# A change to a kernel

A Trainium2 kernel in raw Bass. Each change is traced through the code before it is run; then its result is given, and at the end why.

## The inputs

The reference program's inputs, by name, type and shape:

~~~text
L0_attn_x: float32 [4, 1024, 256]
L0_attn_Wc_down: float32 [256, 128]
L0_attn_Wq_up: float32 [128, 256]
L0_attn_Wkv_up: float32 [128, 32]
L0_attn_Wc_proj: float32 [256, 256]
L0_ffn_centroids: float32 [8, 256]
L0_ffn_ln_g: float32 [8, 256]
L0_ffn_ln_b: float32 [8, 256]
L0_ffn_W1: float32 [8, 256, 1024]
L0_ffn_b1: float32 [8, 1024]
L0_ffn_W2: float32 [8, 1024, 256]
L0_ffn_b2: float32 [8, 256]
~~~

## The kernel

This version passes the check below. Parts that the changes do not touch are left out, as marked.

~~~python
from contextlib import ExitStack
import concourse.bass as bass
import concourse.mybir as mybir
F32 = mybir.dt.float32
BF16 = mybir.dt.bfloat16
I32 = mybir.dt.int32
U32 = mybir.dt.uint32
ALU = mybir.AluOpType
ACT = mybir.ActivationFunctionType
AX = mybir.AxisListType.X
ds = bass.ds
P = 128
B, T, D = 4, 1024, 256
NTOK = B * T
NT = NTOK // P
TB = T // P
NH, HD = 16, 16
LAT = D // 2
GH = 4
NG = NH // GH
NQ = 512
QC = T // NQ
DC = D // P
EPS = 1e-5
SCALE = 1.0 / HD ** 0.5
LOWEST = -3.0e38
E, F = 8, 1024
FC = F // P
NPAR = 2 * DC + FC
NS = NT + E - 1
QPART = (0, 0, 0, 1, 1, 2)
KPART = (0, 1, 2, 0, 1, 0)
NR = len(QPART) * HD
KR = NR + 3
NB = B * NG
LATE = E - 2
QT = 4
RX = 4
OBT = 8
STEPS = [(c, j, max(0, j - c * (NQ // P)) * P) for c in range(QC) for j in range((c + 1) * (NQ // P))]
DIAG = [s for s, (c, j, off) in enumerate(STEPS) if j >= c * (NQ // P)]
LAST = len(STEPS) - 1
C0 = NQ // P - 1
PER = [max(1, NQ // (NQ - off) // 2 * 2) if NQ - off <= NQ // 2 else 1 for _, _, off in STEPS]
UNITS = [[tuple(range(h, h + per)) for h in range(0, GH, per)] for per in PER]
UNIT_AT = [sum(len(u) for u in UNITS[:s]) for s in range(len(STEPS) + 1)]
NU = UNIT_AT[-1]
RB = 4
RING = 4
STB = 3
SUMS = {0: (10,), 1: (11,), 3: (0,), 4: (1, 2), 5: (3,), 7: (4,), 8: (5,), 9: (6,), 10: (7,), 11: (8, 9)}
def unit_of(bank, s):
    w = NQ - STEPS[s][2]
    return bank[:, 0:PER[s] * w].rearrange("p (h q) -> p h q", h=PER[s])
BW = NQ // P
MS = GH * BW
def max_units(c):
    rows = [(h, i) for h in range(GH) for i in range(c * BW, (c + 1) * BW)]
    whole = [(h, i, k, NQ, (k + 1) * BW == i + 1) for h, i in rows for k in range((i + 1) // BW)]
    rests = [(h, i, (i + 1) // BW, (i + 1) % BW * P, True) for h, i in rows if (i + 1) % BW]
    pairs = []
    while rests:
        one = rests.pop(0)
        mate = next(k for k, two in enumerate(rests) if two[3] == NQ - one[3])
        pairs.append([one, rests.pop(mate)])
    return [[m] for m in whole] + pairs
SETS = [max_units(c) for c in range(QC)]
MAXES = SETS[0] + SETS[1]
NM = len(MAXES)
SET_FIRST = [0, len(SETS[0])]
SET_LAST = [len(SETS[0]) - 1, NM - 1]
M_STEPS = 4
FIRST = ("q00", "k", "q01", "q10", "q11")
FIRST_AT = {2: ("q00",), 3: ("k", "q01"), 4: ("q10", "q11")}
PIECES = {"q00": (0, 2), "q01": (0, 6), "k": (1, 3), "q10": (2, 2), "q11": (2, 6)}
ORDER = list(PIECES)
VALUES_AT = (1, 8)
KEYS_AT = (1, 9)
def piece_no(b, name):
    return (b - 1) * len(ORDER) + ORDER.index(name)
def rows_of(name):
    return 2 * QC * HD if name == "k" else P
LEAD = 38
EARLY = 22
MLAT = 5
def schedule():
    cols = [0.0]
    for n in range(NB):
        for s, (_, _, off) in enumerate(STEPS):
            for heads in UNITS[s]:
                cols.append(cols[-1] + len(heads) * (NQ - off) / NQ)
    c0 = cols[UNIT_AT[C0 + 1]]
    def reached(x):
        return EARLY + x * (c0 + LEAD - EARLY) / c0 if x < c0 else x + LEAD
    marks = []
    for r in range(NB):
        for n in range(NM):
            marks.append((NM * r + n, ("max", r, n)))
        for c in range(QC):
            marks.append((NM * r + SET_LAST[c] + MLAT + 0.5, ("m", r, c)))
    marks.append((SET_LAST[0] + 0.3, ("values", 0, None)))
    for b in range(1, B):
        for name, (g, s) in PIECES.items():
            marks.append((reached(cols[NU * (NG * (b - 1) + g) + UNIT_AT[s]]) + 0.2, ("piece", b, name)))
        g, s = VALUES_AT
        marks.append((reached(cols[NU * (NG * (b - 1) + g) + UNIT_AT[s]]) + 0.2, ("values", b, None)))
    marks.sort(key=lambda m: m[0])
    events = [e for _, e in marks]
    at = [sum(v < reached(x) for v, _ in marks) for x in cols]
    return events, at
EVENTS, EVENT_AT = schedule()
FOLD_AT = 6
DONE = []
for event in range(len(EVENTS)):
    if EVENTS[event][0] != "piece":
        DONE.append(event)
    if event and EVENTS[event - 1][0] == "piece":
        DONE.append(event - 1)
DONE_AT = [DONE.index(event) + 1 for event in range(len(EVENTS))]
def beyond(t, start):
    return not isinstance(t, int) or t > start
def inside(t, end):
    return not isinstance(t, int) or t < end
def past(eng, sem, n):
    if beyond(n, 0):
        eng.wait_ge(sem, n)
def alone(eng, spare):
    eng.sem_inc(spare, 1)
def build(nc, x, Wc_down, Wq_up, Wkv_up, Wc_proj, centroids, ln_g, ln_b, W1, b1, W2, b2, out):
    nc.disable_value_cache = True
    with ExitStack() as ctx:
        sb = lambda name, shape, dt=F32: ctx.enter_context(nc.sbuf_tensor(name, shape, dt))
        sem = lambda name: ctx.enter_context(nc.semaphore(name))
        x1_rows = nc.dram_tensor("x1_rows", (NTOK, D), F32, kind="Internal").ap()
        W1s = sb("W1s", [P, DC, E * F])
        ident = sb("ident", [P, P])
        identb = sb("identb", [P, P], BF16)
        eps = sb("eps", [P, 1])
        IDX = sb("IDX", [P, NS], I32)
        EX = sb("EX", [P, NS], I32)
# ... lines 141 to 145 left out
        Y = sb("Y", [P, NT * D])
        LT = sb("LT", [P, NTOK])
        LX = sb("LX", [P, NT, E])
# ... lines 149 to 152 left out
        PT = sb("PT", [P, NPAR, E])
# ... lines 154 to 156 left out
        G = thirds[0:E, 0:NPAR * P]
# ... lines 158 to 168 left out
def load_w2(sp, W2s, w2_v, w2_in, e):
    sp.dma_start(W2s[:, e, :].rearrange("p (c d) -> p c d", c=FC), w2_v[e]).then_inc(w2_in, 16)
def gather_first(pool, Y, x1_rows, IDX, first_x, t):
    pool.indirect_dma_start(out=Y[:, t * D:(t + 1) * D], out_offset=None, in_=x1_rows[:, :],
                            in_offset=bass.IndirectOffsetOnAxis(ap=IDX[:, t:t + 1], axis=0),
                            bounds_check=NTOK - 1, oob_is_err=False).then_inc(first_x[t], 16)
def rows_in(LT, k):
    return LT[:, k * QT * D:(k + 1) * QT * D].rearrange("p (i d) -> p i d", d=D)
def attention(nc, eps, eps2, spare, xv, Wc_down, Wq_up, Wkv_up, Wc_proj, centroids, ident, identb, Y, W1s, w1_v, w1_in,
# ... lines 178 to 180 left out
    with ExitStack() as ctx:
        sb = lambda name, shape, dt=F32: ctx.enter_context(nc.sbuf_tensor(name, shape, dt))
        sem = lambda name: ctx.enter_context(nc.semaphore(name))
        psum = lambda name, shape, dt=F32: ctx.enter_context(nc.psum_tensor(name, shape, dt))
# ... lines 185 to 187 left out
        Q = W2s[:, 0:4, :].rearrange("p e f -> p (e f)").bitcast(BF16)\
            .rearrange("p (g c h q) -> p g c h q", g=NG, c=QC, h=GH)
        room_kv = sb("room_kv", [P, 4 * NQ])
        K = [room_kv[:, k * T // 2:(k + 1) * T // 2].bitcast(BF16) for k in range(2)]
        V = [room_kv[:, T + k * 2 * TB * HD:T + (k + 1) * 2 * TB * HD].rearrange("p (j d u) -> p j d u", j=TB, u=2)
# ... lines 193 to 197 left out
        MP = [sb(f"MP{k}", [P, QC + 1, MS]) for k in range(2)]
        mx = sb("mx", [P, MS])
        mr = sb("mr", [P, 2, MS])
        NMX = [sb(f"NMX{c}", [P, 3, MS], BF16) for c in range(QC)]
        MT = [sb(f"MT{c}", [3 * MS, P], BF16) for c in range(QC)]
# ... lines 203 to 210 left out
        def parts(name):
            if name == "k":
                return [t[:, :] for t in (K1, K2, K3)]
            c = int(name[-1])
            return [t[:, int(name[1]), c * NQ:(c + 1) * NQ] for t in (T1, T2, T3)]
        def weights(name):
            half = 2 * int(name[1])
            return WqT[:, half:half + 2, :, :].rearrange("p g d h -> p (g d h)")
        def piece(pe, b, name, bank):
            if name == "k":
                for c in range(QC):
                    last = pe.matmul(bank[2 * c * HD:2 * (c + 1) * HD, :], Wkv[:, :],
                                     LT[:, b * T + c * NQ:b * T + (c + 1) * NQ], start=True, stop=True)
                return last
            c = int(name[-1])
            return pe.matmul(bank, weights(name), LT[:, b * T + c * NQ:b * T + (c + 1) * NQ], start=True, stop=True)
        def send_keys(sp, b, part):
            for r in range(len(KPART)):
                for c in range(QC):
                    if KPART[r] == part:
                        sp.dma_start(K[b % 2][r * HD:(r + 1) * HD, c * NQ:(c + 1) * NQ],
                                     (K1, K2, K3)[part][2 * c * HD:(2 * c + 1) * HD, :]).then_inc(k_in, 16)
        def send_queries(sp, g, part):
            half, quarter = divmod(g, 2)
            rows = slice(quarter * GH * HD, (quarter + 1) * GH * HD)
            for r in range(len(QPART)):
                for c in range(QC):
                    if QPART[r] == part:
                        sp.dma_start(Q[r * HD:(r + 1) * HD, g, c, :, :].rearrange("d h q -> d (h q)"),
                                     (T1, T2, T3)[part][rows, half, c * NQ:(c + 1) * NQ]).then_inc(q_in[g], 16)
        bank = psum("bank", [P, 8, NQ])
        W = QT * D
        X = Y
        XN = [W1s[:, 0, (2 + k) * F:(3 + k) * F].rearrange("p (i d) -> p i d", i=QT) for k in range(2)]
        XT = [W1s[:, c, e * F:(e + 1) * F].rearrange("p (c t) -> p c t", c=DC) for c, e in ((1, 2), (1, 3), (0, 5))]
        Wd = W1s[:, 0, 4 * F:4 * F + DC * LAT].rearrange("p (c n) -> p c n", c=DC)
        LC = W1s[:, 0, 4 * F + D:4 * F + D + NQ]
        Cn = W1s[0:E, 0, 4 * F + D + NQ:5 * F]
        SD = sb("SD", [P, NT])
        CT = sb("CT", [P, DC, 2 * HD])
# ... lines 251 to 287 left out
        HT = QT - 1
        def x_of(t, i):
            return X[:, t * W + i * D:t * W + (i + 1) * D]
        def normalise(eng, t, i):
            return eng.tensor_scalar(XN[t % 2][:, i, :], x_of(t, i), mv[t % 3][:, i, 0:1], rs[t % 3][:, i:i + 1],
                                     ALU.subtract, ALU.mult)
        def spot(name):
            i = FIRST.index(name)
            return i, room[i % 2][0:rows_of(name), :], left[i][0:rows_of(name), :]
# ... lines 297 to 305 left out
            def made(name, part):
                sp.wait_ge((first1, first2, first3)[part], FIRST.index(name) + 1)
# ... lines 308 to 329 left out
            def third(name):
                i, _, rest = spot(name)
                pool.wait_ge(first2, i + 1)
                pool.tensor_tensor(parts(name)[2], rest, parts(name)[1], ALU.subtract).then_inc(first3, 1)
# ... lines 334 to 350 left out
        def x_logits(dve, b):
            dve.wait_ge(lx_folded, b + 1)
            tiles = slice(b * TB, (b + 1) * TB)
            dve.tensor_tensor(LX[:, tiles, :].rearrange("p (h i) e -> p h i e", h=2),
                              lxp[b][:, 0:TB * E].rearrange("p (i h e) -> p h i e", i=QT, h=2),
                              SD[:, tiles].rearrange("p (h i) -> p h i", h=2).unsqueeze(3)
                              .broadcast_to([P, 2, QT, E]), ALU.mult).then_inc(lx_done, 1)
# ... lines 358 to 360 left out
            def statistics(t, k):
                dve.wait_ge(x_in[t], 16)
                for i in range(QT):
                    last = dve.bn_stats(st[k][:, i, :], x_of(t, i))
                last.then_inc(stats, 1)
                dve.wait_ge(stats, t + 1)
                past(dve, xn_dve, HT * (t - 2))
                past(dve, xn_pool, (QT - HT) * (t - 2))
                for i in range(QT):
                    last = dve.bn_aggr(mv[k][:, i, :], st[k][:, i, :])
                last.then_inc(aggr, 1)
            def inverse(t, k):
                dve.wait_ge(sd_ready, t + 1)
                past(dve, xn_pool, (QT - HT) * (t - 2))
                dve.reciprocal(rs[k][:, :], SD[:, t * QT:(t + 1) * QT]).then_inc(rstd, 1)
            def centre():
                dve.wait_ge(c_in, 16)
                dve.tensor_reduce(cm[0:E, 0:1], Cn, AX, ALU.add).then_inc(c_step, 1)
                dve.wait_ge(c_step, 1)
                dve.tensor_scalar(cm[0:E, 1:2], cm[0:E, 0:1], -1.0 / D, None, ALU.mult).then_inc(c_step, 1)
                dve.wait_ge(c_step, 2)
                dve.tensor_scalar(Cn, Cn, cm[0:E, 1:2], None, ALU.add).then_inc(c_step, 1)
            def remainder(name):
                i, bank, rest = spot(name)
                dve.wait_ge(first1, i + 1)
                dve.tensor_tensor(rest, bank, parts(name)[0], ALU.subtract).then_inc(first_left, 1)
# ... lines 387 to 405 left out
        def down(pe, t):
            pe.wait_ge(xt_copied, t + 1)
            past(pe, lt_copied, t)
            for c in range(DC):
                mm = pe.matmul(ltp, Wd[:, c, :], XT[t % 3][:, c, :], start=c == 0, stop=c == DC - 1)
            mm.then_inc(lt_ready, 1)
        def x_parts(pe, b):
            pe.wait_ge(c_copied, 1)
            if 0 < b < B - 1:
                pe.wait_ge(lx_done, b)
            for h in range(2):
                for c in range(DC):
                    at = 32 * (2 * h + c)
                    mm = pe.matmul(lxp[b][at:at + 32, :], CT[:, c, :], XT[(2 * b + h) % 3][:, c, :], start=True, stop=True)
            mm.then_inc(lx_ready, 1)
        def x_fold(pe, b):
            pe.wait_ge(folds, 3)
            pe.wait_ge(lx_copied, b + 1)
            for i in range(QT):
                mm = pe.matmul(lxp[b][:, 2 * E * i:2 * E * (i + 1)], LC[:, i * P:(i + 1) * P],
                               fold[:, :, :].rearrange("p h e -> p (h e)"), start=True, stop=True)
            mm.then_inc(lx_folded, 1)
        def norm_tensor(pe):
# ... lines 429 to 432 left out
            for t in range(N1):
# ... lines 434 to 453 left out
                for name in FIRST_AT.get(t, ()):
# ... lines 455 to 458 left out
                    past(pe, first_left, i - 1)
                    piece(pe, 0, name, bank).then_inc(first_ready, 1)
        def norm_scalar(act):
            act.wait_ge(eps_set, 1)
            act.activation(root_eps[:, :], eps[:, :], ACT.Sqrt)
            def root(t, k):
                act.wait_ge(aggr, t + 1)
                act.activation(SD[:, t * QT:(t + 1) * QT], mv[k][:, :, 1], ACT.Sqrt, bias=eps[:, :]).then_inc(sd_ready, 1)
            def x_copy(b):
                act.wait_ge(lx_ready, b + 1)
                act.activation(LC, lxp[b], ACT.Copy).then_inc(lx_copied, 1)
            def latent(t, k):
                act.wait_ge(lt_ready, t + 1)
                act.activation(LT[:, t * (QT * P):(t + 1) * (QT * P)], ltp, ACT.Copy).then_inc(lt_copied, 1)
            def second(name):
                i, _, rest = spot(name)
                act.wait_ge(first_left, i + 1)
                act.activation(parts(name)[1], rest, ACT.Copy).then_inc(first2, 1)
# ... lines 477 to 500 left out
        PR = [W2s[:, 4 + k, :].rearrange("p (h q) -> p h q", h=GH) for k in range(RB - 1)]
        late = [W1s[:, c, LATE * F:E * F].rearrange("p (h q) -> p h q", h=GH) for c in range(DC)]
        PR.append(late[0])
        OS, DEN = [late[1][:, c, :] for c in range(QC)], [late[1][:, QC + c, :] for c in range(QC)]
        RC = [sb(f"RC{c}", [P, 2 * GH * NQ // P]) for c in range(QC)]
        den_rows = nc.dram_tensor("den_rows", (QC, 2 * GH, NQ), F32, kind="Internal").ap()
        YT = Y[:, :].rearrange("p (c t) -> p c t", c=DC)
        ST = [bank[:, k, :] for k in range(STB)]
        OB = bank[:, STB, :]
# ... lines 510 to 532 left out
        NQD = NT // QT
        rows = [rows_in(LT, k) for k in range(RX)]
        YC = Y[:, :].rearrange("p (c t) -> p c t", c=DC)
# ... lines 536 to 548 left out
        ROOT = 5
        SOON = 4
# ... lines 551 to 553 left out
        TE = NT + 1
        used = [0]
        def carve(*shape):
            size = 1
            for k in shape:
                size *= k
            at = used[0]
            used[0] += size
            assert used[0] <= 4 * NQ
            flat = room_kv[:, at:at + size]
            if len(shape) == 2:
                return flat.rearrange("p (a b) -> p a b", a=shape[0])
            return flat
# ... lines 567 to 572 left out
        OH = carve(E * TE // 2).bitcast(BF16).rearrange("p (e t) -> p e t", e=E)
# ... lines 574 to 589 left out
        NQT = NT // OBT
        counts_q = Y[:, 0:OBT * P // 2].bitcast(BF16).rearrange("p (q t) -> p q t", t=OBT)
        counts_a = Y[:, NQ:NQ + OBT * NS // 2].bitcast(BF16).rearrange("p (a t) -> p a t", t=OBT)
        TQ = Y[:, 2 * NQ:2 * NQ + NT * P // 2].bitcast(BF16).rearrange("p (q t) -> p q t", t=NT)
        TA = Y[:, 6 * NQ:6 * NQ + NT * 3 * NS // 2].bitcast(BF16).rearrange("p (k a t) -> p k a t", k=3, t=NT)
# ... lines 595 to 605 left out
        def over(ap, shape, axis):
            return ap.unsqueeze(axis).broadcast_to(shape)
        def half_of(t):
            first = QT if t % 2 == 0 else 0
            return bank[:, first:first + QT, :]
        def pj(n):
            return half_of(n // QT)[:, n % QT, :]
# ... lines 613 to 630 left out
        MADE = 15
        def route_masks(pool):
            pool.memset(below[:, :], 1.0).then_inc(made, 1)
            pool.memset(ones[:, :], 1.0).then_inc(made, 1)
            pool.iota(ints[:, :], pattern=[[1, P]], base=0, channel_multiplier=0).then_inc(made, 1)
            pool.iota(intp[:, :], pattern=[[0, 1]], base=0, channel_multiplier=1).then_inc(made, 1)
            pool.wait_ge(made, 4)
            pool.affine_select(out=below[:, :], in_=below[:, :], compare_op=ALU.is_gt, fill=0.0, base=0,
                               pattern=[[1, P]], channel_multiplier=-1).then_inc(made, 1)
            pool.wait_ge(pj_ready, 2 * QT)
            pool.tensor_copy(counts_q, over(ints[:, :], [P, P, OBT], 2)).then_inc(made, 1)
            pool.memset(keep, 1.0).then_inc(made, 1)
            pool.memset(OH, 0.0).then_inc(made, 1)
            pool.tensor_copy(iota, ints[:, 0:2 * NT]).then_inc(made, 1)
            pool.tensor_scalar(first_slot, ints[:, 0:NT], float(P), None, ALU.mult).then_inc(made, 1)
            pool.tensor_scalar(prio, ints[:, 0:E], -1.0, float(E), ALU.mult, ALU.add).then_inc(made, 1)
            pool.tensor_scalar(part, intp[:, :], -1.0, float(P), ALU.mult, ALU.add).then_inc(made, 1)
            pool.tensor_scalar(backward, ints[:, 0:NT], -1.0, float(NT - 1), ALU.mult, ALU.add).then_inc(made, 1)
            pool.wait_ge(made, 13)
            pool.memset(keep[:, :, 0:1], 0.0).then_inc(made, 1)
            pool.tensor_scalar(counts_a, counts_q[:, 0:NS, :], float(P), None, ALU.mult).then_inc(made, 1)
        def route_tensor(pe):
            pe.wait_ge(wp_step, 6)
            for n in range(NT):
                if n == 0:
                    pe.wait_ge(normed, QC * NG * (B - 1) // 2)
                if n == QT:
                    pe.wait_ge(exp_done, NU * NB)
                if n == QT + 3:
                    pe.wait_ge(o_copied, QC * NB)
# ... lines 661 to 669 left out
        def route_scalar(act):
            for t in range(NQD):
                for n in range(QT * t, QT * (t + 1)):
                    act.wait_ge(pj_ready, n + 1)
                    past(act, squared, n - 1)
                    act.activation(square[n % 2], pj(n)[:, 0:D], ACT.Square,
                                   accum_out=ssq[:, n:n + 1]).then_inc(squared, 1)
                act.wait_ge(squared, QT * (t + 1))
                act.activation(sd2[:, t * QT:(t + 1) * QT], ssq[:, t * QT:(t + 1) * QT], ACT.Sqrt, bias=eps[:, :],
                               scale=1.0 / D).then_inc(sd2_ready, 1)
        def route_vector(dve, begin, end):
            def logits(t):
                cols = slice(t * QT, (t + 1) * QT)
                dve.wait_ge(lg_step, 2 * t + 1)
                dve.tensor_tensor(lg[:, cols, :], tl[t % 2][:, :, :], LX[:, cols, :], ALU.add).then_inc(lg_step, 1)
            for t in range(begin, end):
                cols = slice(t * QT, (t + 1) * QT)
                n = ROOT * t
                dve.wait_ge(sd2_ready, t + 1)
                dve.reciprocal(rs2[:, cols], sd2[:, cols]).then_inc(root, 1)
                dve.wait_ge(root, n + 1)
                dve.scalar_tensor_tensor(out=nt[0][:, cols], in0=ssq[:, cols], scalar=EPS * D, in1=rs2[:, cols],
                                         op0=ALU.add, op1=ALU.mult).then_inc(root, 1)
                dve.wait_ge(root, n + 2)
                dve.tensor_tensor(nt[1][:, cols], nt[0][:, cols], rs2[:, cols], ALU.mult).then_inc(root, 1)
                dve.wait_ge(root, n + 3)
                dve.tensor_scalar(nt[2][:, cols], nt[1][:, cols], -0.5 / D, 1.5, ALU.mult, ALU.add).then_inc(root, 1)
                dve.wait_ge(root, n + 4)
                dve.tensor_tensor(nt[0][:, cols], nt[2][:, cols], rs2[:, cols], ALU.mult).then_inc(root, 1)
                dve.wait_ge(root, n + 5)
                past(dve, lg_step, 2 * (t - 1))
                dve.tensor_tensor(tl[t % 2][:, :, :], half_of(t)[:, :, D:D + E],
                                  nt[0][:, cols].unsqueeze(2).broadcast_to([P, QT, E]), ALU.mult).then_inc(lg_step, 1)
                if t == NQD - 1:
                    logits(t)
                    choose(dve)
                dve.wait_ge(xr_in[t % RX], 16 * (t // RX + 1))
                for i in range(QT):
                    row = rows[t % RX][:, i, :]
                    dve.scalar_tensor_tensor(out=row, in0=pj(t * QT + i)[:, 0:D],
                                             scalar=nt[0][:, t * QT + i:t * QT + i + 1], in1=row,
                                             op0=ALU.mult, op1=ALU.add).then_inc(x1_ready, 1)
                if t < NQD - 1:
                    logits(t)
# ... lines 714 to 729 left out
        def sort_scalar(act):
            act.wait_ge(par_t, 1)
            act.activation(PT[:, :, :].rearrange("p k e -> p (k e)"), ptp, ACT.Copy)
        def choose(dve):
            dve.wait_ge(made, MADE)
            dve.wait_ge(lg_step, 2 * NQD)
            dve.tensor_reduce(best, lg, AX, ALU.max).then_inc(rt, 1)
            dve.wait_ge(rt, 1)
            dve.tensor_tensor(tie, lg, over(best, [P, NT, E], 2), ALU.is_equal).then_inc(rt, 1)
            dve.wait_ge(rt, 2)
            dve.tensor_tensor(tie, tie, over(prio, [P, NT, E], 1), ALU.mult).then_inc(rt, 1)
            dve.wait_ge(rt, 3)
            dve.tensor_reduce(best, tie, AX, ALU.max).then_inc(rt, 1)
            dve.wait_ge(rt, 4)
            dve.tensor_tensor(OH[:, :, 1:TE], tie.rearrange("p t e -> p e t"), over(best, [P, E, NT], 1),
# ... lines 745 to 747 left out
            def then(ins):
                n[0] += 1
                ins.then_inc(rt, 1)
                dve.wait_ge(rt, n[0])
# ... lines 752 to 789 left out
        def parts_sent(eng, b, name):
            if name == "k":
                eng.wait_ge(k_in, 16 * QC * len(QPART) * b)
            else:
                for g in (2 * int(name[1]), 2 * int(name[1]) + 1):
                    eng.wait_ge(q_in[g], 16 * QC * len(QPART) * b)
        @block.tensor
        def _(pe):
            def values(b, bank):
                for j in range(TB):
                    last = pe.matmul(bank[:, j * HD:(j + 1) * HD], LT[:, b * T + j * P:b * T + (j + 1) * P],
                                     Wkv[:, HD:2 * HD], start=True, stop=True)
                return last
            def neg_max(r, c, bank):
                pe.wait_ge(nmx_ready, QC * r + c + 1)
                return pe.transpose(bank[0:3 * MS, 0:P // 2].bitcast(BF16), NMX[c][:, :, :], identb[:, :])
            def maxes(r, n, bank):
                b, g = divmod(r, NG)
                if n == 0:
                    pe.wait_ge(k_in, 16 * QC * len(QPART) * (b + 1))
                    pe.wait_ge(q_in[g], 16 * QC * len(QPART) * (b + 1))
                at = 0
                for h, i, k, w, _ in MAXES[n]:
                    last = pe.matmul(bank[:, at:at + w], Q[0:NR, g, i // BW, h, i % BW * P:(i % BW + 1) * P],
                                     K[b % 2][0:NR, k * NQ:k * NQ + w], start=True, stop=True)
                    at += w
                return last
            def event(k):
                kind, a, b = EVENTS[k]
                if k >= RING:
                    pe.wait_ge(ring_done, DONE_AT[k - RING])
                bank = ring[k % RING]
                if kind == "max":
                    last = maxes(a, b, bank)
                elif kind == "m":
                    last = neg_max(a, b, bank)
                elif kind == "values":
                    last = values(a, bank)
                else:
                    last = piece(pe, a, b, bank[0:rows_of(b), :])
                last.then_inc(ring_ready, 1)
            def scores(n, s, u):
                c, j, off = STEPS[s]
                b, g = divmod(n, NG)
                if u == UNIT_AT[s] and j == 0:
                    pe.wait_ge(m_in[g][c], 16 * (b + 1))
                t = NU * n + u
                if t >= STB:
                    pe.wait_ge(exp_done, t - STB + 1)
# ... lines 839 to 843 left out
            def pv(n, s):
                c, j, off = STEPS[s]
                pe.wait_ge(exp_done, NU * n + UNIT_AT[s + 1])
                if s in DIAG:
                    pe.wait_ge(masked, len(DIAG) * n + DIAG.index(s) + 1)
# ... lines 849 to 852 left out
                if s == 0 and n % NG == 0:
                    pe.wait_ge(ring_done, DONE_AT[EVENTS.index(("values", n // NG, None))])
                for h in range(GH):
                    last = pe.matmul(OB[32 * h:32 * h + 32, off:NQ],
                                     V[n // NG % 2][:, j, :, :].rearrange("p d u -> p (d u)"),
                                     PR[(len(STEPS) * n + s) % RB][:, h, off:NQ], start=j == 0, stop=s in (C0, LAST))
                last.then_inc(pv_done, 1)
            norm_tensor(pe)
# ... lines 861 to 870 left out
            for n in range(NB):
                for s in range(len(STEPS)):
                    for u in range(UNIT_AT[s], UNIT_AT[s + 1]):
                        scores(n, s, u)
                        for k in range(EVENT_AT[NU * n + u], EVENT_AT[NU * n + u + 1]):
                            event(k)
                    for t in SUMS.get(s, ()):
# ... lines 878 to 889 left out
                    if n == NB - 1 and s == 7:
# ... lines 891 to 895 left out
                        last.then_inc(wp_turned, 1)
            for t in (LAST - 1, LAST):
                pv(NB - 1, t)
            route_tensor(pe)
            sort_tensor(pe)
        @block.scalar
        def _(act):
            def second(b, name):
                act.wait_ge(ring_done, DONE_AT[EVENTS.index(("piece", b, name))])
                parts_sent(act, b, name)
                act.activation(parts(name)[1], R1[0:rows_of(name), :], ACT.Copy).then_inc(part2, 1)
            def out_copy(n, c):
                act.wait_ge(pv_done, len(STEPS) * n + (LAST if c else C0) + 1)
                past(act, o_out[c], 32 * n)
                act.activation(OS[c], OB[:, :], ACT.Copy).then_inc(o_copied, 1)
            norm_scalar(act)
            for n in range(NB):
                b, g = divmod(n, NG)
                for s, (c, j, off) in enumerate(STEPS):
# ... lines 915 to 917 left out
                    for u in range(UNIT_AT[s], UNIT_AT[s + 1]):
                        heads = UNITS[s][u - UNIT_AT[s]]
                        act.wait_ge(st_ready, NU * n + u + 1)
                        if u == UNIT_AT[s] and t >= RB:
                            act.wait_ge(pv_done, t - RB + 1)
                        act.activation(PR[t % RB][:, heads[0]:heads[-1] + 1, off:NQ], unit_of(ST[(NU * n + u) % STB], s),
                                       ACT.Exp, scale=SCALE).then_inc(exp_done, 1)
                    if s == C0 + 3:
# ... lines 926 to 933 left out
        def _(dve):
            def first_part(k, b, name):
                parts_sent(dve, b, name)
                dve.tensor_copy(parts(name)[0], ring[k % RING][0:rows_of(name), :]).then_inc(part1, 1)
            def residual(k):
                _, b, name = EVENTS[k]
                dve.wait_ge(part1, piece_no(b, name) + 1)
                dve.wait_ge(part3, piece_no(b, name))
                rows = rows_of(name)
                dve.tensor_tensor(R1[0:rows, :], ring[k % RING][0:rows, :], parts(name)[0], ALU.subtract)\
                   .then_inc(ring_done, 1)
            def values(k, b):
                v = ring[k % RING][:, 0:TB * HD].rearrange("p (j d) -> p j d", j=TB)
                past(dve, pv_done, len(STEPS) * NG * (b - 1))
                dve.tensor_copy(V[b % 2][:, :, :, 0], v).then_inc(ring_done, 1)
            def max_rows(k, r, c):
                b, g = divmod(r, NG)
                if r:
                    dve.wait_ge(m_in[(r - 1) % NG][c], 16 * ((r - 1) // NG + 1))
                dve.tensor_copy(MT[c][:, :], ring[k % RING][0:3 * MS, 0:P // 2].bitcast(BF16)).then_inc(ring_done, 1)
            def take_max(k, r, n):
# ... lines 955 to 958 left out
                if any(chunk[-1] for chunk in chunks):
                    past(dve, ring_done, done - 2)
                at = 0
                for h, i, key, w, diag in chunks:
                    c = i // BW
                    dst = MP[r % 2][:, c + key, h * BW + i % BW:h * BW + i % BW + 1]
                    src = ring[k % RING][:, at:at + w]
                    if diag:
                        op = dve.tensor_tensor_reduce(junk[:, done % 2, at:at + w], src, causal[:, NQ - w:NQ], 1.0, LOWEST,
                                                      ALU.add, ALU.max, dst)
                    else:
                        op = dve.tensor_reduce(dst, src, AX, ALU.max)
                    at += w
                op.then_inc(ring_done, 1)
            def merge(k, r):
                dve.wait_ge(ring_done, DONE_AT[k])
                past(dve, nmx_ready, QC * r)
                dve.tensor_tensor(mx[:, :], MP[r % 2][:, 1, :], MP[r % 2][:, 2, :], ALU.max).then_inc(merged, 1)
            def inverse(n, c):
                dve.wait_ge(o_out[c], 32 * (n + 1))
                dve.reciprocal(RC[c][:, :], RC[c][:, :]).then_inc(inverted, 1)
            def centre_rows():
                dve.wait_ge(wp_in, 16)
                dve.tensor_reduce(cm[:, 0:DC], Wpx[:, :, 0:D], AX, ALU.add).then_inc(wp_step, 1)
                dve.wait_ge(wp_step, 1)
                dve.tensor_scalar(cm[:, DC:2 * DC], cm[:, 0:DC], -1.0 / D, None, ALU.mult).then_inc(wp_step, 1)
                dve.wait_ge(wp_step, 2)
                for c in range(DC):
                    dve.tensor_scalar(Wpx[:, c, 0:D], Wpx[:, c, 0:D], cm[:, DC + c:DC + c + 1], None, ALU.add)\
                       .then_inc(wp_step, 1)
            def events(lo, hi):
                for k in range(lo, hi):
                    kind, a, b = EVENTS[k]
                    dve.wait_ge(ring_ready, k + 1)
                    if kind == "max":
                        take_max(k, a, b)
                    elif kind == "m":
                        max_rows(k, a, b)
                    elif kind == "values":
                        values(k, a)
                    else:
                        first_part(k, a, b)
                    if k and EVENTS[k - 1][0] == "piece":
                        residual(k - 1)
                    if EVENTS[k][0::2] == ("max", SET_LAST[1]) and a == NB - 1:
                        merge(k, a)
                    if k and EVENTS[k - 1][0::2] == ("max", SET_LAST[1]) and EVENTS[k - 1][1] < NB - 1:
                        merge(k - 1, EVENTS[k - 1][1])
            norm_vector(dve)
            dve.wait_ge(masks_made, 6)
            dve.wait_ge(ones_set, 6)
            events(0, FOLD_AT + 2)
            x_logits(dve, B - 1)
            events(FOLD_AT + 2, EVENT_AT[0])
            for n in range(NB):
                for s in range(len(STEPS)):
                    events(EVENT_AT[NU * n + UNIT_AT[s]], EVENT_AT[NU * n + UNIT_AT[s + 1]])
                    if n == NB - 1 and s == 4:
                        centre_rows()
                    if n == NB - 1 and s == 7:
                        dve.wait_ge(wp_turned, 1)
                        dve.tensor_copy(R1[:, :], ring[0]).then_inc(wp_step, 1)
                    if n == NB - 1 and s == 8:
                        dve.wait_ge(wp_turned, 2)
                        dve.tensor_copy(Wpx[:, :, D:D + E], ring[1][:, 0:DC * E].rearrange("p (c e) -> p c e", c=DC))\
                            .then_inc(wp_step, 1)
                    if s == C0 + 6 and n % 2:
                        inverse(n, 0)
                    if s == 7 and n and n % 2 == 0:
                        inverse(n - 1, 1)
            route_vector(dve, 0, 1)
            inverse(NB - 1, 1)
            route_vector(dve, 1, NQD)
            sort_vector(dve)
        @block.gpsimd
        def _(pool):
            def third(b, name, left):
                pool.wait_ge(part2, piece_no(b, name) + 1)
                parts_sent(pool, b, name)
                _, p2, p3 = parts(name)
                pool.tensor_tensor(p3, left, p2, ALU.subtract).then_inc(part3, 1)
            def split_max(r, c):
                k = EVENTS.index(("max", r, SET_LAST[c]))
                pool.wait_ge(ring_done, DONE_AT[k])
                if r:
                    pool.wait_ge(ring_ready, EVENTS.index(("m", r - 1, c)) + 1)
                if c:
                    pool.wait_ge(merged, r + 1)
                alone(pool, spare)
                base = M_STEPS * (QC * r + c)
                step = [0]
                def then(op):
                    step[0] += 1
                    op.then_inc(m_step, 1)
                    pool.wait_ge(m_step, base + step[0])
                n0, n1, n2 = (NMX[c][:, a, :] for a in range(3))
# ... lines 1055 to 1060 left out
            def normalise(n, c):
                b, g = divmod(n, NG)
                pool.wait_ge(den_in[c], 16 * (n // 2 + 1))
                y = YT[:, g // 2, b * T + c * NQ:b * T + (c + 1) * NQ]
                pool.tensor_tensor(y, y, DEN[c], ALU.mult).then_inc(normed, 1)
            def splits(lo, hi):
                for k in range(lo, hi):
                    kind, r, n = EVENTS[k]
                    if kind == "max" and n in SET_LAST:
                        split_max(r, SET_LAST.index(n))
            norm_gpsimd(pool)
            splits(0, EVENT_AT[0])
            for n in range(NB):
                b, g = divmod(n, NG)
                for s in range(len(STEPS)):
                    t = len(STEPS) * n + s
                    if s in DIAG:
                        off = STEPS[s][2]
                        pool.wait_ge(exp_done, NU * n + UNIT_AT[s + 1])
                        alone(pool, spare)
                        p = PR[t % RB][:, :, off:off + P]
                        pool.affine_select(out=p, in_=p, compare_op=ALU.is_ge, fill=0.0, base=0,
                                           pattern=[[0, GH], [1, P]], channel_multiplier=-1).then_inc(masked, 1)
                    splits(EVENT_AT[NU * n + UNIT_AT[s]], EVENT_AT[NU * n + UNIT_AT[s + 1]])
                    for name in PIECES:
                        if (g, s - 2) == PIECES[name] and b < B - 1:
                            third(b + 1, name, R1[0:rows_of(name), :])
                    if s == 1 and n and n % 2 == 0:
                        normalise(n - 1, 0)
                    if s == LAST and n and n % 2 == 0:
                        normalise(n - 1, 1)
            normalise(NB - 1, 0)
            route_masks(pool)
            normalise(NB - 1, 1)
            for k in range(RX):
                pool.wait_ge(x1_out[k], 16 * (NQD // RX))
            pool.wait_ge(idx_ready, 1)
            gather_first(pool, Y, x1_rows, IDX, first_x, 0)
        @block.sync
        def _(sp):
            def keys(b):
                for part, made in enumerate((part1, part2, part3)):
                    sp.wait_ge(made, piece_no(b, "k") + 1)
                    send_keys(sp, b, part)
            def queries(b, g):
                for part, made in enumerate((part1, part2, part3)):
                    if b:
                        sp.wait_ge(made, piece_no(b, f"q{g // 2}1") + 1)
                    send_queries(sp, g, part)
            def send_max(r, c):
                b, g = divmod(r, NG)
                sp.wait_ge(ring_done, DONE_AT[EVENTS.index(("m", r, c))])
                sp.dma_start(Q[NR:NR + 3, g, c, :, :].rearrange("a h q -> a (h q)"), MT[c][:, :]).then_inc(m_in[g][c], 16)
            def send_out(n, c):
                b, g = divmod(n, NG)
                sp.wait_ge(o_copied, QC * n + c + 1)
                rows = slice(g % 2 * GH * HD, (g % 2 + 1) * GH * HD)
                y = YT[rows, g // 2, b * T + c * NQ:b * T + (c + 1) * NQ]
                sp.dma_start(y, OS[c][0:P:2, :]).then_inc(o_out[c], 16)
                past(sp, den_out[c], 16 * (n // 2))
                sp.dma_start(RC[c][rows, :], OS[c][1:P:2 * HD, :]).then_inc(o_out[c], 16)
            def store_den(n, c):
                sp.wait_ge(inverted, n // 2 * QC + c + 1)
                past(sp, den_in[c], 16 * (n // 2))
                sp.dma_start(den_rows[c], RC[c][:, :]).then_inc(den_out[c], 16)
            def spread_den(n, c):
                sp.wait_ge(den_out[c], 16 * (n // 2 + 1))
                past(sp, normed, (n // 2 - 1) * QC + c + 1)
                sp.dma_start(DEN[c], den_rows[c].unsqueeze(1).broadcast_to([2 * GH, HD, NQ])).then_inc(den_in[c], 16)
            def sends(lo, hi):
                for k in range(lo, hi):
                    kind, r, c = EVENTS[k]
                    if kind == "m":
                        send_max(r, c)
            norm_sync(sp)
            queries(0, 1)
            sends(0, EVENT_AT[0])
            for n in range(NB):
                b, g = divmod(n, NG)
                for s in range(len(STEPS)):
# ... lines 1141 to 1146 left out
                    if s == 4 and n == NB - 3:
                        sp.dma_start(Wpx[:, :, 0:D], Wc_proj.rearrange("(c p) n -> p c n", p=P)).then_inc(wp_in, 16)
                        for last in (("piece", B - 1, "q11"), ("values", B - 1, None)):
                            sp.wait_ge(ring_ready, EVENTS.index(last) + 1)
                        for g in range(NG):
                            sp.wait_ge(q_in[g], 16 * QC * len(QPART) * B)
                        load_w2(sp, W2s, w2_v, w2_in, E - 1)
                        for k in range(RX):
                            sp.dma_start(rows_in(LT, k), xv[:, k * QT:(k + 1) * QT, :]).then_inc(xr_in[k], 16)
                    if s == 4 and n >= NB - 2:
                        sp.wait_ge(exp_done, NU * n)
                        for e in ((0, 1), (2,))[n - NB + 2]:
                            load_w2(sp, W2s, w2_v, w2_in, e)
                    if s == 4 and n < LATE:
                        sp.dma_start(W1s[:, :, n * F:(n + 1) * F], w1_v[n]).then_inc(w1_in, 16)
                    if b < B - 1:
                        if s == 1 and g:
                            sp.wait_ge(exp_done, NU * n)
                            queries(b + 1, g - 1)
                        if (g, s) == KEYS_AT:
                            keys(b + 1)
                    if s == 1 and g == 0 and b:
                        sp.wait_ge(exp_done, NU * n)
                        queries(b, NG - 1)
                    sends(EVENT_AT[NU * n + UNIT_AT[s]], EVENT_AT[NU * n + UNIT_AT[s + 1]])
                    if s == 3 and n:
                        send_out(n - 1, 1)
                    if s == C0 + 4:
                        send_out(n, 0)
                    if n % 2 and s == C0 + 7:
                        store_den(n, 0)
                    if n % 2 and s == C0 + 8:
                        spread_den(n, 0)
                    if n and n % 2 == 0 and s == 8:
                        store_den(n - 1, 1)
                    if n and n % 2 == 0 and s == 9:
                        spread_den(n - 1, 1)
            send_out(NB - 1, 1)
            sp.wait_ge(st_ready, NU * NB)
            load_w2(sp, W2s, w2_v, w2_in, NG - 1)
            at = 0
            for part in params:
                sp.dma_start(G[:, at:at + part.shape[1]], part[:, :]).then_inc(par_in, 16)
                at += part.shape[1]
            route_sync(sp, store_den, spread_den)
def experts(nc, spare, b2, ident, eps, eps2, Y, W1s, w1_in, W2s, w2_in, x1_rows, LT, IDX, EX, PT, first_x, out):
    with ExitStack() as ctx:
        sb = lambda name, shape, dt=F32: ctx.enter_context(nc.sbuf_tensor(name, shape, dt))
        sem = lambda name: ctx.enter_context(nc.semaphore(name))
        psum = lambda name, shape, dt=F32: ctx.enter_context(nc.psum_tensor(name, shape, dt))
        RING = 8
        FH = F // NQ
        b2s = sb("b2s", [P, E * D])
        XG = sb("XG", [P, D])
        X1, XF = Y[:, 0:RING * D], Y[:, RING * D:2 * RING * D]
        XN = sb("XNf", [P, D])
        XNT = sb("XNT", [P, DC, P])
        WS = LT[:, 0:DC * F].rearrange("p (c f) -> p c f", c=DC)
        HT = [LT[:, DC * F + k * F:DC * F + (k + 1) * F].rearrange("p (f t) -> p f t", f=FC) for k in range(2)]
        z0 = sb("z0", [P, D])
        z1 = sb("z1", [P, D])
        on = sb("on", [P, D])
        O = sb("O", [P, D])
# ... lines 1210 to 1241 left out
        AHEAD = 3
        block = ctx.enter_context(nc.Block())
        def expert(eng, t):
            return eng.value_load(EX[0:1, ds(t, 1)], min_val=0, max_val=E - 1)
        def norms_of(t):
            have = [k for k, u in enumerate((t - 1, t + AHEAD)) if 0 <= u < NS]
            return have[0], have[-1] + 1
        def steps(eng, step, first, end):
            for t in range(first):
                step(t, t % 2)
            with eng.Fori(0, (end - first) // 2) as t2:
                for i in range(first, first + 2):
                    step(2 * t2 + i, i % 2)
            for t in range(first + (end - first) // 2 * 2, NS):
                step(t, t % 2)
        def ring(buf, t):
            return buf[:, ds((t % RING) * D, D)]
        @block.sync
        def _(sp):
            sp.wait_ge(first_x[1], 16)
            sp.dma_start(b2s[:, :], b2.rearrange("(u e) d -> u (e d)", u=1).broadcast_to([P, E * D])).then_inc(b2_in, 16)
        @block.gpsimd
        def _(pool):
            def gather(t):
                pool.wait_ge(x1_kept, t)
                alone(pool, spare)
                pool.tensor_copy(ig[:, :], IDX[:, ds(t, 1)]).then_inc(ig_set, 1)
                pool.wait_ge(ig_set, t - RING + 1)
                alone(pool, spare)
                pool.indirect_dma_start(out=XG[:, :], out_offset=None, in_=x1_rows[:, :],
                                        in_offset=bass.IndirectOffsetOnAxis(ap=ig[:, :], axis=0),
                                        bounds_check=NTOK - 1, oob_is_err=False).then_inc(gathered, 16)
            def keep(t):
                pool.wait_ge(gathered, 16 * (t - RING + 1))
                alone(pool, spare)
                pool.tensor_copy(ring(X1, t), XG[:, :]).then_inc(x1_kept, 1)
            def scatter(t):
                past(pool, scattered, 16 * t)
                alone(pool, spare)
                pool.tensor_copy(io[:, :], IDX[:, ds(t, 1)]).then_inc(io_set, 1)
                pool.wait_ge(io_set, t + 1)
                pool.wait_ge(o_ready, t + 1)
                alone(pool, spare)
                pool.indirect_dma_start(out=out.rearrange("b t d -> (b t) d"),
                                        out_offset=bass.IndirectOffsetOnAxis(ap=io[:, :], axis=0),
                                        in_=O[:, :], in_offset=None,
                                        bounds_check=NTOK - 1, oob_is_err=False).then_inc(scattered, 16)
# ... lines 1289 to 1306 left out
        def _(pe):
            def turn_x(t):
                pe.wait_ge(xn_ready, t + 1)
                past(pe, xnt_ready, DC * t)
                for c in range(DC):
                    last = pe.transpose(xp[:, c * P:(c + 1) * P], XN[:, c * P:(c + 1) * P], ident[:, :])
                last.then_inc(xt_ready, 1)
            def up(t, k):
                pe.wait_ge(xnt_ready, DC * (t + 1))
                for i in range(FH):
                    pe.wait_ge(ws_ready, FH * t + i + 1)
                    for f in range(FC // FH):
                        at = (i * (FC // FH) + f) * P
                        for c in range(DC):
                            mm = pe.matmul(hp[k][i][:, f, :], WS[:, c, at:at + P], XNT[:, c, :],
                                           start=c == 0, stop=c == DC - 1)
                    mm.then_inc(h_ready, 1)
            def down(t, k, e):
                past(pe, z0_ready, t)
                pe.wait_ge(relued, FC * (t + 1))
                for f in range(FC):
                    mm = pe.matmul(yp[:, :], HT[k][:, f, :], W2s[:, ds(e, 1), f * D:(f + 1) * D],
                                   start=f == 0, stop=f == FC - 1)
                mm.then_inc(y_ready, 1)
            def step(t, k):
                e = expert(pe, t)
                if inside(t + 1, NS):
                    up(t + 1, 1 - k)
                if inside(t + 2, NS):
                    turn_x(t + 2)
                down(t, k, e)
# ... lines 1338 to 1344 left out
            def roots(t, lo, hi):
                act.wait_ge(aggr, t + AHEAD + 1)
                last = act.activation(sd[:, lo:hi], mv[:, lo:hi, 1], ACT.Sqrt, bias=eps[:, :])
                if hi == 2:
                    last = act.activation(sd[:, 2:3], mv[:, 1, 1:2], ACT.Sqrt, bias=eps2[:, :], scale=1.0 + EPS)
                last.then_inc(rooted, 1)
            def copy_w(t):
                e = expert(act, t)
                for i in range(FH):
                    past(act, h_ready, FH * (t - 1) + i + 1 if beyond(t, 0) else 0)
                    act.activation(WS[:, :, i * NQ:(i + 1) * NQ], W1s[:, :, ds(e * F + i * NQ, NQ)], ACT.Copy)\
                       .then_inc(ws_ready, 1)
            def relu(t, k):
                e = expert(act, t)
                past(act, y_ready, t - 1)
                for i in range(FH):
                    act.wait_ge(h_ready, FH * t + i + 1)
                    for f in range(FC // FH):
                        ff = i * (FC // FH) + f
                        act.activation(HT[k][:, ff, :], hp[k][i][:, f, :], ACT.Relu,
                                       bias=PT[:, 2 * DC + ff, ds(e, 1)]).then_inc(relued, 1)
            def step(t, k):
                roots(t, *(norms_of(t) if isinstance(t, int) else (0, 2)))
                if inside(t + 2, NS):
                    copy_w(t + 2)
                if inside(t + 1, NS):
                    relu(t + 1, 1 - k)
# ... lines 1372 to 1381 left out
            def affine(t, e):
                dve.wait_ge(xt_ready, t + 1)
                past(dve, h_ready, FH * t)
                for c in range(DC):
                    dve.tensor_scalar(XNT[:, c, :], xp[:, c * P:(c + 1) * P], PT[:, c, ds(e, 1)],
                                      PT[:, DC + c, ds(e, 1)], ALU.mult, ALU.add).then_inc(xnt_ready, 1)
# ... lines 1388 to 1426 left out
                def apply(slot, root, dst, src):
                    return dve.tensor_scalar(dst, src, mv[:, slot, 0:1], rs[:, root:root + 1], ALU.subtract, ALU.mult)
# ... lines 1429 to 1445 left out
_INS = ['L0_attn_x', 'L0_attn_Wc_down', 'L0_attn_Wq_up', 'L0_attn_Wkv_up', 'L0_attn_Wc_proj', 'L0_ffn_centroids',
        'L0_ffn_ln_g', 'L0_ffn_ln_b', 'L0_ffn_W1', 'L0_ffn_b1', 'L0_ffn_W2', 'L0_ffn_b2']
_OUTS = [((4, 1024, 256), 'float32')]
def kernel(**inputs):
# ... lines 1450 to 1455 left out
    for name in _INS:
        a = _np.ascontiguousarray(inputs[name])
        arrays[f"in_{name}_dram"] = a
        args.append(nc.dram_tensor(f"in_{name}_dram", a.shape, _mybir.dt.from_np(a.dtype), kind="ExternalInput").ap())
    for i, (shape, dtype) in enumerate(_OUTS):
        dt = _mybir.dt.from_np(_np.dtype(dtype))
        args.append(nc.dram_tensor(f"out_{i}_dram", shape, dt, kind="ExternalOutput").ap())
# ... lines 1463 to 1467 left out
~~~

## The check

Each version is built for the chip and then run in the instruction-level simulator with its race detector on. The run must end, and the outputs must be finite and agree with the reference within bounds. A version can fail by a data race, a semaphore race, a deadlock, NaN or inf, wrong values, a read of memory that it has not written, or a refusal by the build. The simulator fills memory that was never written with NaN and refuses most reads of bytes that still belong to an earlier tile.

## Change 1, to the kernel above

~~~diff
--- before.py
+++ after.py
@@ -83,6 +83,7 @@
 LEAD = 38
 EARLY = 22
 MLAT = 5
+WORK = {"max": 1.0, "m": 0.3, "values": 0.5, "piece": 2.2}
 def schedule():
     cols = [0.0]
     for n in range(NB):
@@ -107,6 +108,14 @@
     marks.sort(key=lambda m: m[0])
     events = [e for _, e in marks]
     at = [sum(v < reached(x) for v, _ in marks) for x in cols]
+    for n in range(1, NB - 2):
+        first, end = at[NU * n], at[NU * (n + 1)]
+        load = [0.0]
+        for kind, _, _ in events[first:end]:
+            load.append(load[-1] + WORK[kind])
+        for u in range(NU):
+            share = (cols[NU * n + u] - cols[NU * n]) / (cols[NU * (n + 1)] - cols[NU * n]) * load[-1]
+            at[NU * n + u] = first + sum(k <= share for k in load[1:])
     return events, at
 EVENTS, EVENT_AT = schedule()
 FOLD_AT = 6
@@ -1024,7 +1033,7 @@
                             .then_inc(wp_step, 1)
                     if s == C0 + 6 and n % 2:
                         inverse(n, 0)
-                    if s == 7 and n and n % 2 == 0:
+                    if s == 5 and n and n % 2 == 0:
                         inverse(n - 1, 1)
             route_vector(dve, 0, 1)
             inverse(NB - 1, 1)
@@ -1087,7 +1096,7 @@
                             third(b + 1, name, R1[0:rows_of(name), :])
                     if s == 1 and n and n % 2 == 0:
                         normalise(n - 1, 0)
-                    if s == LAST and n and n % 2 == 0:
+                    if s == 10 and n and n % 2 == 0:
                         normalise(n - 1, 1)
             normalise(NB - 1, 0)
             route_masks(pool)
@@ -1177,9 +1186,9 @@
                         store_den(n, 0)
                     if n % 2 and s == C0 + 8:
                         spread_den(n, 0)
+                    if n and n % 2 == 0 and s == 6:
+                        store_den(n - 1, 1)
                     if n and n % 2 == 0 and s == 8:
-                        store_den(n - 1, 1)
-                    if n and n % 2 == 0 and s == 9:
                         spread_den(n - 1, 1)
             send_out(NB - 1, 1)
             sp.wait_ge(st_ready, NU * NB)
~~~

### Trace

**1. The diff.**
- `WORK` gives a weight per event kind.
- In `schedule()`, `at` is rewritten for blocks n = 1..13. The order of `events` stays. What changes is the unit after which the tensor engine issues each event, and the step in which vector, gpsimd and sync process it. This touches the ring banks and `ring_ready`, `ring_done`, `part1..3`, `nmx_ready`, `m_in`.
- Vector: `inverse(n-1,1)` moves from s 7 to 5 (RC[1], `o_out[1]`, `inverted`).
- Gpsimd: `normalise(n-1,1)` moves from s 11 to 10 (DEN[1], YT, `den_in[1]`, `normed`).
- Sync: `store_den(n-1,1)` moves from 8 to 6, `spread_den` from 9 to 8.

**2. Constants.** The offsets give units per step 4,4,2,1,4,4,4,4,4,4,2,1, so UNIT_AT = 0,4,8,10,11,15,19,23,27,31,35,37,38 and NU = 38. In column cost y, the steps start at 0,4,7,9,10,14,18,22,26,30,33,35 and end at 36. SETS have 10 and 26 entries, so NM = 36 and SET_LAST = [9,35]. DIAG is 0..3 and 8..11.

**3. Is the new table well formed?** At u = 0 the share is 0 and every load is positive, so `at[NU*n] = first`. `at[NU*(n+1)]` is still the old value when block n uses it, and the next pass sets it to the same number. Within a block the shares rise, so the counts are monotone. At u = 37 the last event is not counted, but the next block's first entry counts it. Every event is issued exactly once and in the same order, so `DONE_AT` and `piece_no` stay right.

**4. Contents of a block.** Relative to 36n+38, a block holds 36 maxes at 0..35, m(n,1) at 2.5 and m(n+1,0) at 12.5. Blocks g = 0 and 2 with b < 3 add pieces at 7.2 and 18.2. Blocks g = 1 with b < 3 add `k` at 9.2 and values at 26.2. Total loads are 36.6 plain, 41 for two pieces, 39.3 for g = 1 with b < 3.

**5. Can scalar wait for a piece that tensor issues only after later exps?** `second` waits for `ring_done`, which counts the residual, and vector does the residual after the event following the piece.
Block n = 2, q10: cumulative 8+0.3+2.2 = 10.5, so y ≥ 9.22 and it is issued after u = 10 (step 3; formerly step 2). The next max, 11.5, needs y ≥ 10.10, so it follows u = 11 in step 4. `scores` at u = 11 waits for `exp_done` through unit 8. Scalar's call of `second` is in omitted lines. `third` runs at piece step + 2, here step 4, so the call plausibly lies between steps 2 and 4. Even at the end of step 2 units 0..9 are exponentiated, which is enough for u = 11. The intervening pv(0) needs exp, mask 0 and scalar's copy of the previous block, and `m_in[g][1]` comes from step 0 (step 7). No cycle.

**6. The other pieces.** q11: 19+0.6+4.4 = 24, y ≥ 21.07; its successor 25 gives y ≥ 21.95. Both follow u = 22, the last unit of step 6, and u = 22 needs exp through 19. q00 and q01 of blocks 4 and 8 have the same numbers.
`k` in block 1: 10+0.3+2.2 = 12.5, y ≥ 11.45, after u = 12; its successor 13.5, y ≥ 12.37, after u = 13. Scores at u = 13 need exp through unit 10, which is all of step 3, so a wait anywhere from the end of step 3 on is met. By that bound it is the tightest margin. Gpsimd's third for `k` is at step 5, which has no mask; for q10 at step 4 masks 0..3 are already issued. Sync's `keys` is at step 9, later than both.
Values: 30.3, y ≥ 27.76, still step 8.

**7. The max chain.** m(n,1): load 3.3, y at most 3.25, so step 0. Scores at step 4 wait for it, and sync sends it in step 0. m(n+1,0) lands in step 4. `split_max(r,0)` for max 9 (relative 7) has load 8.3, y from 7.3 to 8.2, step 2 as before.
Max 35 (relative 33) has two events behind it: y ≥ 34.0 to 34.3, y_end 35, step 10. Its successor, which triggers `merge`, needs y about 35.0 to 35.1 and so falls in step 11. Gpsimd therefore stands in step 10 on `merged` before issuing mask 11. Does tensor need mask 11 first? Between step 10 and that event it does pv(7) (not in DIAG) and scores u = 37, which need exp 35. Exp of step 11 needs pv(7) only. pv(8) and pv(9) come after and need masks already issued. pv(11) is in the next block's step 1. The chain closes.

**8. Does moving events expose a buffer?** First parts still wait through `parts_sent`; residuals for `part3`; MT for `m_in`; values for `pv_done >= 48(b-1)`; ring banks for `ring_done, DONE_AT[k - RING]`. These are fixed counts; none depends on the step in which an event is placed. `queries` overwrites group g-1 after `exp_done >= NU*n`; the maxes reading that group were issued in block n-2 and its start, before the scores that wait implies. Two maxes of the new batch in block g = 2 wait for `q_in[0]` and `k_in` explicitly.

**9. Vector inverse at s = 5.** It waits for `o_out[1] >= 32n`. `send_out(n-1,1)` is on sync at s = 3. It needs `o_copied`, from pv 11 at tensor step 1; that copy must precede OB's reuse, and exp of step 4 needs pv(0). That copy does not depend on this inverse. Full counts of 32 cover both DMAs, and the next send to `o_out[1]` is in block n+1.

**10. Sync at 6 and 8.** Store waits for `inverted >= (n-1)//2*QC+2`; the order of increments is kept, since c = 0 is inverted at s = 9 of the odd block. Vector's step 5 needs tensor through step 5, which needs only `m_in` already sent. Spread waits for the full `den_out[1]`, so the DRAM rows have landed; the Trainium skill (DMA: Bandwidth & Descriptors) makes the full completion increment the ordering between dependent DMAs. Its write into DEN[1] waits for `normed` of the previous pair.

**11. Gpsimd at s = 10.** It waits for `den_in[1]` before mask 11. Sync reaching 8 passes `send_out(n,0)` at s = 7, fed by pv(3) in tensor step 5 and mask 3. None of that needs mask 11. The normalise order stays c = 0, then c = 1. In block 14, whose table is unchanged, the same chain holds, and sync's s = 4 wait is `exp_done >= NU*14`.

**12. Tail.** Block 13's sync waits for `ring_ready` of the last piece and values, issued by block 10 in unchanged order. Block 15 is odd and keeps its steps.

**13. Left out.** Scalar's `second` and copy positions, parts of `scores`, `take_max`, `split_max`, and a few sync lines are not shown; nothing is assumed faulty there.

**14. Weighing.** The riskiest changes are the delayed `k` and q10 pieces, closed by the `exp_done, t - STB + 1` slack of three score banks, and the late merge, closed by pv(7) needing no mask. No operand, shape or memory changes. The forecast is a pass, with the remaining risk in scalar's unseen position.

Verdict before the run: it passes the check (chance of passing: 88 in 100).

### Result

The version passed the check. It also gave the right result on a Trainium2 chip.

## Why change 1 passed

A near version deadlocked:

~~~text
DeadlockException: Deadlock detected!
simulate(): machine quiescent with 8 timeline(s) still parked — deadlock:
  Core 0: ACT waits for PE, PE waits for SP, SP waits for ACT.
  The program has branches, so an instruction said to be still to come may never run.
  Core 0: ACT is stuck at I-6047 (EventSemaphore, just before kernel.py:932): st_ready (Sem174) is 581 and must be >= 582. PE I-4193 (Matmult, kernel.py:850) would add 1, but comes 1 instruction after I-4192, where PE is stuck; 26 more instructions would add to it.
[cut]
~~~

From that version to this one:

~~~diff
--- before.py
+++ after.py
@@ -109,5 +109,5 @@
     events = [e for _, e in marks]
     at = [sum(v < reached(x) for v, _ in marks) for x in cols]
-    for n in range(1, NB):
+    for n in range(1, NB - 2):
         first, end = at[NU * n], at[NU * (n + 1)]
         load = [0.0]
@@ -1034,5 +1034,5 @@
                     if s == C0 + 6 and n % 2:
                         inverse(n, 0)
-                    if s == 7 and n and n % 2 == 0:
+                    if s == 5 and n and n % 2 == 0:
                         inverse(n - 1, 1)
             route_vector(dve, 0, 1)
@@ -1097,5 +1097,5 @@
                     if s == 1 and n and n % 2 == 0:
                         normalise(n - 1, 0)
-                    if s == LAST and n and n % 2 == 0:
+                    if s == 10 and n and n % 2 == 0:
                         normalise(n - 1, 1)
             normalise(NB - 1, 0)
@@ -1187,7 +1187,7 @@
                     if n % 2 and s == C0 + 8:
                         spread_den(n, 0)
+                    if n and n % 2 == 0 and s == 6:
+                        store_den(n - 1, 1)
                     if n and n % 2 == 0 and s == 8:
-                        store_den(n - 1, 1)
-                    if n and n % 2 == 0 and s == 9:
                         spread_den(n - 1, 1)
             send_out(NB - 1, 1)
~~~

The riskiest place is the end of the new loop, `for n in range(1, NB - 2)`. Blocks 14 and 15 keep the old table. The code decides the case: `scores` at the first unit of step 4 waits on `m_in[g][c]` for c = 1, so the event `("m", n, 1)` must be issued before unit 11 of block n.

That event has mark 36n + 40.5. Each of blocks 1 to 13 holds 36 maxes, three ahead of it and 33 behind it, so its load of 3.3 puts it in step 0. In block 15 it is the only event left, since the last max has mark 575 and the block starts at 578. Spreading would make the load 0.3, and `k <= share` is first met at the block's end, after unit 37. With the old table, 580.5 is passed at y = 3, after unit 2.

The near version used `range(1, NB)`. Its message fits: `st_ready` is 581 and must be 582, and 582 = 38·15 + 12, which is unit 11 of block 15. The 26 further increments end at 608. PE's wait on SP is likely `pe.wait_ge(m_in[g][c], 16 * (b + 1))`. SP's wait on ACT is likely `o_copied` in `send_out(n, 0)` at step 7, ahead of its step-11 `sends`. Leaving out block 14 as well is not shown to be needed.

The trace in hindsight. The forecast was right. Step 7 decided it for blocks 1 to 13: m(n,1) lands in step 0, before the step 4 scores. The trace never asked why the range ends at `NB - 2`, so block 15, where spreading breaks this, went unexamined.

Step 7 is false in "m(n+1,0) lands in step 4": in blocks 1, 5 and 9 the load is 15.8 of 39.3, y ≥ 14.47, after unit 15, step 5. Step 8 is false in "issued in block n-2 and its start": maxes 0 and 1 of that batch come at the end of block n-3, the rest in n-2.

Step 5 guessed the place of `second`, which is left out; the pass settles that doubt for the simulator, and the chip run gave the right result.

To carry over. When a schedule is respread in proportion to each block's own work, compute the last blocks by hand: where few events remain, one that the same block consumes early can slide to its end.
